# A change to a kernel

A Trainium2 kernel in raw Bass. Each change is traced through the code before it is run; then its result is given, and at the end why.

## The inputs

From the reference program:

~~~python
kernel_name = 'mk_gnn_ffn_d4_gnn_r16_832aa2'
~~~

The reference program's inputs, by name, type and shape:

~~~text
x: float32 [3125, 256]
src: int32 [50000]
dst: int32 [50000]
edge_type_16: int32 [50000]
edge_weight1: float32 [50000, 1]
L0_gnn_W1_l: float32 [256, 256]
L0_gnn_b1: float32 [256]
L0_gnn_W1_r: float32 [256, 256]
L0_gnn_W2_l: float32 [256, 256]
L0_gnn_b2: float32 [256]
L0_gnn_W2_r: float32 [256, 256]
L0_ffn_gamma: float32 [256]
L0_ffn_beta: float32 [256]
L0_ffn_Wr: float32 [256, 8]
L0_ffn_br: float32 [8]
L0_ffn_W1: float32 [8, 256, 512]
L0_ffn_b1: float32 [8, 512]
L0_ffn_W2: float32 [8, 512, 256]
L0_ffn_b2: float32 [8, 256]
L1_gnn_weight: float32 [8, 256, 256]
L1_gnn_w_comp: float32 [16, 8]
L1_gnn_h_bias: float32 [256]
L1_gnn_loop_weight: float32 [256, 256]
L1_ffn_gate_w: float32 [256, 8]
L1_ffn_gate_b: float32 [8]
L1_ffn_w1: float32 [8, 256, 1024]
L1_ffn_b1: float32 [8, 1024]
L1_ffn_w2: float32 [8, 1024, 256]
L1_ffn_b2: float32 [8, 256]
L2_gnn_W: float32 [256, 256]
L2_gnn_att: float32 [4, 128]
L2_ffn_Wg: float32 [256, 8]
L2_ffn_bg: float32 [8]
L2_ffn_W1: float32 [8, 256, 512]
L2_ffn_b1: float32 [8, 512]
L2_ffn_W2: float32 [8, 512, 256]
L2_ffn_b2: float32 [8, 256]
L3_gnn_W1: float32 [256, 256]
L3_gnn_al1: float32 [4, 64]
L3_gnn_ar1: float32 [4, 64]
L3_gnn_b1: float32 [256]
L3_gnn_W2: float32 [256, 256]
L3_gnn_al2: float32 [4, 64]
L3_gnn_ar2: float32 [4, 64]
L3_gnn_b2: float32 [256]
L3_ffn_sW1: float32 [256, 256]
L3_ffn_sb1: float32 [256]
L3_ffn_sW2: float32 [256, 128]
L3_ffn_sb2: float32 [128]
L3_ffn_sW3: float32 [128, 256]
L3_ffn_sb3: float32 [256]
L3_ffn_eW1: float32 [4, 256, 128]
L3_ffn_eb1: float32 [4, 128]
L3_ffn_eW2: float32 [4, 128, 64]
L3_ffn_eb2: float32 [4, 64]
L3_ffn_eW3: float32 [4, 64, 256]
L3_ffn_eb3: float32 [4, 256]
L3_ffn_gW: float32 [256, 4]
L3_ffn_gb: float32 [4]
~~~

## The kernel

This version passes the check below. Parts that the changes do not touch are left out, as marked.

~~~python
from contextlib import ExitStack
import concourse.bass as bass
from concourse import mybir
F32 = mybir.dt.float32
BF16 = mybir.dt.bfloat16
I32 = mybir.dt.int32
ALU = mybir.AluOpType
ACT = mybir.ActivationFunctionType
AX = mybir.AxisListType.X
P = 128
N = 3125
NT = -(-N // P)
NP = NT * P
TAIL = N - (NT - 1) * P
D = 256
KD = D // P
E = 50000
EP, EC = 125, 400
GS = 256
GC = GS // P
NG = (E - NT) // GS + NT
R = 16
NB = 8
HEADS = 4
HC = D // HEADS
TW = D + HEADS
U = 5
NI = NT // U
RING = 4
EPS = 1e-5
FAR = -1.0e30
FLT_MAX = 3.4028234663852886e38
assert EP * EC == E and NT % U == 0 and NG % RING == 0
class Stage:
    def __init__(self, nc, name):
        self.nc, self.name, self.sems, self.ctx = nc, name, [], ExitStack()
    def sb(self, name, shape, dt=F32):
        return self.ctx.enter_context(self.nc.sbuf_tensor(f"{self.name}_{name}", shape, dt))
    def ps(self, name, shape, dt=F32):
        return self.ctx.enter_context(self.nc.psum_tensor(f"{self.name}_{name}", shape, dt))
    def sem(self, name):
        self.sems.append(self.nc.alloc_semaphore(f"{self.name}_{name}"))
        return self.sems[-1]
    def block(self):
        return self.blocks.enter_context(self.nc.Block())
    def __enter__(self):
        self.blocks = ExitStack()
        return self
    def __exit__(self, *failed):
        self.blocks.close()
        self.nc.clear_and_free_semaphores(self.sems)
        self.nc.all_engine_barrier()
        self.ctx.close()
class Own:
    def __init__(self, eng, sem):
        self.eng, self.sem, self.total, self.base, self.n = eng, sem, 0, 0, 0
    def loop(self, i, per):
        self.total += self.n
        self.n, self.base, self.per = 0, self.total + i * per, per
    def end(self, count):
        assert self.n == self.per, (self.n, self.per)
        self.total += count * self.per
        self.base, self.n = self.total, 0
    def step(self, ins):
        ins.then_inc(self.sem, 1)
        self.n += 1
        self.eng.wait_ge(self.sem, self.base + self.n)
# ... lines 68 to 72 left out
    m.slots = nc.dram_tensor("slots", (NG * GS, 4), I32).ap()
# ... lines 74 to 87 left out
        hot = st.sb("hot", [EP, EC, NT])
# ... lines 89 to 106 left out
        block = st.block()
# ... lines 108 to 196 left out
        block = st.block()
# ... lines 198 to 214 left out
def norm(nc, m, name, source, table=None, scale_shift=None):
# ... lines 216 to 223 left out
        block = st.block()
# ... lines 225 to 266 left out
def over_tiles(nc, m, name, sources, weights, width, bias, epilogue, prologue=None, per=(1, 1), XT=None,
               transposed=(), store=None, scalar_step=None, extra=None):
    S = len(sources)
    K = S * KD
    with Stage(nc, name) as st:
        rows = st.sb("rows", [P, U, S * D])
# ... lines 273 to 275 left out
        turned = st.ps("turned", [P, 2, 512])
        total = st.ps("total", [P, 2, 512])
        own, loaded, rows_in, turned_in, cols_in, total_in, taken = (
            st.sem(n) for n in ("own", "loaded", "rows_in", "turned_in", "cols_in", "total_in", "taken"))
# ... lines 280 to 283 left out
        st.post, st.posted, st.stored = post, posted, stored
        block = st.block()
# ... lines 286 to 350 left out
        def _(pe):
# ... lines 352 to 357 left out
            def product(t, s):
# ... lines 359 to 379 left out
def flat(buf, t):
    return buf[:, bass.ds(t, 1), :].rearrange("p a d -> p (a d)")
# ... lines 382 to 385 left out
def over_edges(nc, m, name, table, column, weighted=False):
    width = D if weighted else TW
    with Stage(nc, name) as st:
        slot = st.sb("slot", [P, RING, GC, 4], I32)
        got = st.sb("got", [P, RING, GC, TW])
        hot = st.sb("hot", [P, RING, GC, P])
        agg = st.ps("agg", [P, RING, 512])
        slot_in = [st.sem(f"slot_in{s}") for s in range(RING)]
        rows_in = [st.sem(f"rows_in{s}") for s in range(RING)]
        own, hot_in, summed, added, turn, cleared = (st.sem(n) for n in ("own", "hot_in", "summed", "added", "turn", "cleared"))
        block = st.block()
        @block.sync
        def _(sp):
            slots = m.slots.rearrange("(c p) w -> p c w", p=P)
# ... lines 400 to 404 left out
        def _(gp):
            gp.wait_ge(cleared, 1)
            with gp.Fori(0, NG // RING) as i:
                for s in range(RING):
                    gp.wait_ge(slot_in[s], i * 16 + 16)
                    gp.sem_inc(turn)
                    for k in range(GC):
                        gp.indirect_dma_start(out=got[:, s, k, 0:D], out_offset=None, in_=table,
                                              in_offset=bass.IndirectOffsetOnAxis(ap=slot[:, s, k, column:column + 1], axis=0)
                                              ).then_inc(rows_in[s], 16)
        @block.vector
        def _(v):
# ... lines 417 to 421 left out
            with v.Fori(0, NG // RING) as i:
                window = []
# ... lines 424 to 475 left out
def gates(nc, m, name, experts, kind):
    with Stage(nc, name) as st:
        shape = [P, NT, experts]
        iota = st.sb("iota", [P, experts])
# ... lines 480 to 482 left out
        own, counted, asked, raised = (st.sem(n) for n in ("own", "counted", "asked", "raised"))
        block = st.block()
# ... lines 485 to 490 left out
        def _(v):
            me = Own(v, own)
            def spread(ap):
                return ap.unsqueeze(2).broadcast_to(shape)
            def exp():
                v.sem_inc(asked)
                asks[0] += 1
                v.wait_ge(raised, asks[0])
# ... lines 499 to 537 left out
def add_biases(nc, m, name, biases, gated=None):
    count = sum(b.shape[0] for b in biases)
    with Stage(nc, name) as st:
        b = st.sb("b", [count, D])
        gate = st.sb("gate", [P, U, count])
        turned = st.ps("turned", [P, U, P])
        total = st.ps("total", [P, U, 512])
        cold = st.sb("cold", [count, U, P])
        own, loaded, gate_in, turned_in, cold_in, total_in = (
            st.sem(n) for n in ("own", "loaded", "gate_in", "turned_in", "cold_in", "total_in"))
        block = st.block()
        @block.sync
        def _(sp):
            at = 0
# ... lines 552 to 580 left out
def bias_columns(nc, m, name, vectors, out):
    count = sum(x.shape[0] * x.shape[1] // P for x in vectors)
    with Stage(nc, name) as st:
        rows = st.sb("rows", [count, P])
        turned = st.ps("turned", [P, count])
        loaded, turned_in, copied = st.sem("loaded"), st.sem("turned_in"), st.sem("copied")
        block = st.block()
        @block.sync
        def _(sp):
            at = 0
# ... lines 591 to 603 left out
def experts_over_all(nc, m, name, w1, w2):
    count, _, H = w1.shape
    MB = H // P
    WIDE = U * P
    HALF = WIDE // 2
# ... lines 609 to 611 left out
    with Stage(nc, name) as st:
# ... lines 613 to 621 left out
        block = st.block()
# ... lines 623 to 631 left out
        def _(pe):
            def first(i, n):
# ... lines 634 to 636 left out
                for q in range(MB * 2):
                    mb, half = divmod(q, 2)
                    c = (i * UNITS + n) * MB * 2 + q
                    at = sp * WIDE + half * HALF
# ... lines 641 to 662 left out
        def _(a):
            a.sem_inc(act_in, HB)
            a.sem_inc(out_in, 2 * U)
            with a.Fori(0, count // RINGE) as i:
                for n in range(UNITS):
# ... lines 668 to 672 left out
                    for q in range(MB * 2):
                        mb, half = divmod(q, 2)
                        a.wait_ge(hid_in, (i * UNITS + n) * MB * 2 + q + 1)
                        nc.scalar.activation(act[:, n % 2, mb, half * HALF:(half + 1) * HALF], hid[:, q % HB, 0:HALF], ACT.Gelu,
                                             bias=b1s[:, n // NI, mb:mb + 1]).then_inc(act_in, 1)
# ... lines 678 to 693 left out
def relations(nc, m, name, bases, comp, table):
    PAIRS = R // 2
    BANKS = 4
    with Stage(nc, name) as st:
# ... lines 698 to 700 left out
        rows = st.sb("rows", [P, U, D])
        cols = st.sb("cols", [P, U, KD, P])
        outs = st.sb("outs", [P, U, R, D])
        turned = st.ps("turned", [P, 2, 512])
        total = st.ps("total", [P, BANKS, 512])
        own, loaded, mixed, rows_in, turned_in, cols_in, total_in, by_act, by_dve = (
            st.sem(n) for n in ("own", "loaded", "mixed", "rows_in", "turned_in", "cols_in", "total_in", "by_act", "by_dve"))
        outs_free, stored = st.sem("outs_free"), [st.sem(f"stored{s}") for s in range(U)]
        block = st.block()
# ... lines 710 to 750 left out
        def _(a):
            with a.Fori(0, NI) as i:
# ... lines 753 to 756 left out
                for s in range(U):
# ... lines 758 to 761 left out
                    for j in range(0, PAIRS, 2):
                        a.wait_ge(total_in, t * PAIRS + j + 1)
                        nc.scalar.copy(outs[:, s, 2 * j:2 * j + 2, :].rearrange("p r d -> p (r d)"), total[:, j % BANKS, :]).then_inc(by_act, 1)
        @block.tensor
        def _(pe):
            pe.wait_ge(mixed, 1)
            def turn(t, s):
                pe.wait_ge(rows_in, t + 1)
# ... lines 770 to 773 left out
                ins.then_inc(turned_in, 1)
            def product(t, s):
# ... lines 776 to 796 left out
        me.step(v.scalar_tensor_tensor(out=flat(m.X, t), in0=tmp[:, s, :], scalar=0.0, in1=flat(m.X, t), op0=ALU.max, op1=ALU.add))
    return epilogue
def take_places(nc, m, name, capacity, room):
    EX = 8
    with Stage(nc, name) as st:
        shape = [P, NT, EX]
        hot, ahead, excl = (st.sb(n, shape) for n in ("hot", "ahead", "excl"))
        zeros = st.sb("zeros", [P, NT])
        iota_e, node = st.sb("iota_e", [P, EX]), st.sb("node", [P, NT])
        pos, expert, kept, lost, rowf, spare = (st.sb(n, [P, NT]) for n in ("pos", "expert", "kept", "lost", "rowf", "spare"))
        sums = st.ps("sums", [P, 2, 512])
        own, counted, asked, summed = (st.sem(n) for n in ("own", "counted", "asked", "summed"))
        block = st.block()
# ... lines 810 to 816 left out
        def _(pe):
            pe.wait_ge(asked, 1)
            nc.tensor.matmul(sums[:, 0, 0:NT * EX], m.earlier[:, :], hot[:, :, :].rearrange("p t e -> p (t e)"), start=True, stop=True)
            nc.tensor.matmul(sums[:, 1, 0:NT * EX], m.ones[:, :], hot[:, :, :].rearrange("p t e -> p (t e)"), start=True, stop=True).then_inc(summed, 1)
# ... lines 821 to 853 left out
def clear_rows(nc, name, table, count):
    with Stage(nc, name) as st:
        per = count // P
        zeros = st.sb("zeros", [P, per * D])
        made, out = st.sem("made"), st.sem("out")
        block = st.block()
# ... lines 860 to 863 left out
        def _(sp):
            sp.wait_ge(made, 1)
            sp.dma_start(table[0:count, :].rearrange("(p t) d -> p (t d)", p=P), zeros[:, :]).then_inc(out, 16)
            sp.wait_ge(out, 16)
def experts_with_room(nc, m, name, taken_rows, made_rows, w1, w2, b2, room):
    count, _, H = w1.shape
    MB = H // P
    RT = room // P
    B = 2
    HB, YB = 3, 2
    with Stage(nc, name) as st:
        rows = st.sb("rows", [P, B, RT, D])
# ... lines 876 to 882 left out
        turned = st.ps("turned", [P, KD, 512])
        hid = st.ps("hid", [P, HB, 512])
        out = st.ps("out", [P, YB, 512])
        w_in = [st.sem(f"w_in{u}") for u in range(B)]
        stored = [st.sem(f"stored{u}") for u in range(B)]
        own, outs_free, done, turned_in, cols_in, hid_in, act_in, out_in, out_taken = (
            st.sem(n) for n in ("own", "outs_free", "done", "turned_in", "cols_in", "hid_in", "act_in", "out_in", "out_taken"))
        block = st.block()
        @block.sync
        def _(sp):
            def load(e, u):
                sp.wait_ge(done, e + 1)
                sp.dma_start(rows[:, u, :, :], taken_rows[bass.ds(e * room, room), :].rearrange("(t p) d -> p t d", p=P)).then_inc(w_in[u], 16)
                sp.dma_start(w1s[:, u, :, :], w1[bass.ds(e, 1)].rearrange("a (k p) h -> p (a k) h", p=P)).then_inc(w_in[u], 16)
                sp.dma_start(w2s[:, u, :, :], w2[bass.ds(e, 1)].rearrange("a (k p) d -> p (a k) d", p=P)).then_inc(w_in[u], 16)
                sp.dma_start(b2s[:, u, :], b2[bass.ds(e, 1), :]).then_inc(w_in[u], 16)
# ... lines 899 to 902 left out
        def _(gp):
            with gp.Fori(0, count // B) as i:
                for u in range(B):
                    e = i * B + u
                    gp.wait_ge(out_taken, YB + e * RT + RT)
                    gp.dma_start(made_rows[bass.ds(e * room, room), :].rearrange("(t p) d -> p t d", p=P), outs[:, u, :, :]).then_inc(stored[u], 16)
# ... lines 909 to 911 left out
        def _(pe):
            with pe.Fori(0, count // B) as i:
                for u in range(B):
# ... lines 915 to 919 left out
                    ins.then_inc(turned_in, 1)
# ... lines 921 to 935 left out
        def _(a):
            a.sem_inc(act_in, HB - 1)
            with a.Fori(0, count // B) as i:
                for u in range(B):
                    e = i * B + u
                    nc.scalar.copy(b1s[:, u, :], m.B1[:, bass.ds(e * MB, MB)]).then_inc(own, 1)
                    a.wait_ge(own, e + 1)
                    a.wait_ge(turned_in, e + 1)
                    nc.scalar.copy(cols[:, u, :, :].rearrange("p k n -> p (k n)"), turned[:, :, 0:room].rearrange("p k n -> p (k n)")).then_inc(cols_in, 1)
                    for mb in range(MB):
                        a.wait_ge(hid_in, e * MB + mb + 1)
                        nc.scalar.activation(act[:, u, mb, :], hid[:, mb % HB, 0:room], ACT.Relu, bias=b1s[:, u, mb:mb + 1]).then_inc(act_in, 1)
        @block.vector
        def _(v):
            v.sem_inc(out_taken, YB)
            v.sem_inc(done, B)
            v.sem_inc(outs_free, B)
            with v.Fori(0, count // B) as i:
                for u in range(B):
                    v.wait_ge(outs_free, i * B + u + 1)
                    for j in range(RT):
                        v.wait_ge(out_in, (i * B + u) * RT + j + 1)
                        v.tensor_copy(outs[:, u, j, :], out[:, j % YB, 0:D]).then_inc(out_taken, 1)
                    v.sem_inc(done)
def gather_back(nc, m, name, rows):
    LIMIT = 10000.0
    with Stage(nc, name) as st:
        idx = st.sb("idx", [P, U], I32)
        got = st.sb("got", [P, U, D])
        val, mask, low = st.sb("val", [P, U, D]), st.sb("mask", [P, U, D]), st.sb("low", [P, U, D])
        own, staged, got_in, turn = (st.sem(n) for n in ("own", "staged", "got_in", "turn"))
        block = st.block()
        @block.gpsimd
        def _(gp):
            with gp.Fori(0, NI) as i:
                gp.wait_ge(staged, i + 1)
                gp.sem_inc(turn)
                for s in range(U):
                    gp.indirect_dma_start(out=got[:, s, :], out_offset=None, in_=rows,
                                          in_offset=bass.IndirectOffsetOnAxis(ap=idx[:, s:s + 1], axis=0)).then_inc(got_in, 16)
        @block.vector
        def _(v):
            me = Own(v, own)
            with v.Fori(0, NI) as i:
                v.tensor_copy(idx[:, :], m.GET[:, bass.ds(i * U, U)]).then_inc(staged, 1)
# ... lines 981 to 988 left out
                me.step(v.tensor_tensor(mask[:, :, :], got[:, :, :], mask[:, :, :], ALU.subtract))
                me.step(v.tensor_tensor(got[:, :, :], mask[:, :, :], mask[:, :, :], ALU.mult))
                me.step(v.tensor_scalar(got[:, :, :], got[:, :, :], -1.0, 1.0, ALU.mult, ALU.add))
                me.step(v.tensor_tensor(low[:, :, :], low[:, :, :], got[:, :, :], ALU.mult))
                me.step(v.scalar_tensor_tensor(out=low[:, :, :], in0=mask[:, :, :], scalar=LIMIT, in1=low[:, :, :], op0=ALU.mult, op1=ALU.add))
                x = m.X[:, bass.ds(i * U, U), :]
                me.step(v.tensor_tensor(x, x, low[:, :, :], ALU.add))
            me.end(NI)
class Spread:
    def __init__(self, st, vectors):
        self.vectors = vectors
        self.tile = st.sb("spread", [P, len(vectors), D])
        self.loaded = st.sem("spread_in")
    def load(self, dma):
        for k, vector in enumerate(self.vectors):
            out = self.tile[:, k, :]
            if len(vector.shape) == 2:
                out = out.rearrange("p (h c) -> p h c", h=HEADS)
            dma.dma_start(out, vector.partition_broadcast(P)).then_inc(self.loaded, 16)
    def wait(self, eng):
        eng.wait_ge(self.loaded, 16 * len(self.vectors))
def heads(buf, t):
    return buf[:, bass.ds(t, 1), :].rearrange("p a (h c) -> p (a h) c", h=HEADS)
def attention_terms(nc, m, name, weight, transposed, to_source, to_destination):
    kept = {}
    def extra(st):
        kept["spread"] = Spread(st, [to_source, to_destination])
        kept["product"] = st.sb("product", [P, HEADS, HC])
        return kept["spread"]
    def prologue(v, me):
        kept["spread"].wait(v)
        me.step(v.memset(m.STATE[:, :, :], FAR))
    def epilogue(v, me, t, s, total):
        here = bass.ds(t, 1)
        rows = heads(m.AGG, t)
        product = kept["product"][:, :, :]
        spread = kept["spread"].tile
        me.step(v.tensor_copy(rows[:, :, 0:HC], total.rearrange("p (h c) -> p h c", h=HEADS)))
# ... lines 1027 to 1204 stand in the diff
        weight, inverse = st.sb("weight", [P, NT, HEADS]), st.sb("inverse", [P, NT, HEADS])
        empty = st.sb("empty", [P, NT, HEADS])
        value = st.sb("value", [P, NT, D])
        low = st.sb("low", [P, 2, U, D])
        own, low_in, exp_in = st.sem("own"), st.sem("low_in"), st.sem("exp_in")
        block = st.block()
        @block.sync
        def _(sp):
            if spread:
                spread.load(sp)
        @block.vector
        def _(v):
            me = Own(v, own)
            sums_of_weights = m.AGG[:, :, :].rearrange("p t (h c) -> p t h c", h=HEADS)[:, :, :, HC]
            if bias is None:
                me.step(v.tensor_scalar(weight[:, :, :], sums_of_weights, 1e-16, None, ALU.add))
            else:
                me.step(v.tensor_scalar(empty[:, :, :], sums_of_weights, 0.0, None, ALU.is_le))
                me.step(v.tensor_tensor(weight[:, :, :], sums_of_weights, empty[:, :, :], ALU.add))
                spread.wait(v)
            me.step(v.reciprocal(inverse[:, :, :], weight[:, :, :]))
            def before(g):
                part = slice(g * U, (g + 1) * U)
                here = value[:, part, :]
                for t in range(g * U, (g + 1) * U):
                    ins = v.tensor_tensor(value[:, t, :].rearrange("p (h c) -> p h c", h=HEADS),
                                          m.AGG[:, t, :].rearrange("p (h c) -> p h c", h=HEADS)[:, :, 0:HC],
                                          inverse[:, t, :].unsqueeze(2).broadcast_to([P, HEADS, HC]), ALU.mult)
                me.step(ins)
                if residual is not None:
                    me.step(v.tensor_tensor(here, here, residual[:, part, :], ALU.add))
                if bias is not None:
                    me.step(v.tensor_tensor(here, here, spread.tile[:, 0:1, :].broadcast_to([P, U, D]), ALU.add))
                v.tensor_scalar(low[:, g % 2, :, :], here, 0.0, None, ALU.min).then_inc(low_in, 1)
            def after(g):
                part = slice(g * U, (g + 1) * U)
                here = value[:, part, :]
                v.wait_ge(exp_in, g + 1)
                me.step(v.scalar_tensor_tensor(out=here, in0=here, scalar=0.0, in1=low[:, g % 2, :, :], op0=ALU.max, op1=ALU.add))
                if add_to:
                    me.step(v.scalar_tensor_tensor(out=out[:, part, :], in0=here, scalar=-1.0, in1=out[:, part, :], op0=ALU.add, op1=ALU.add))
                else:
                    me.step(v.tensor_scalar(out[:, part, :], here, -1.0, None, ALU.add))
            for g in range(NI):
                before(g)
                if g:
                    after(g - 1)
            after(NI - 1)
        @block.scalar
        def _(a):
            for g in range(NI):
                a.wait_ge(low_in, g + 1)
                nc.scalar.activation(low[:, g % 2, :, :], low[:, g % 2, :, :], ACT.Exp).then_inc(exp_in, 1)
def store_rows(nc, name, rows, table):
    with Stage(nc, name) as st:
        out = st.sem("out")
        block = st.block()
        @block.sync
        def _(sp):
            sp.dma_start(table.rearrange("(t p) d -> p t d", p=P), rows[:, :, :]).then_inc(out, 16)
            sp.wait_ge(out, 16)
# ... lines 1266 to 1272 stand in the diff
        attention_out(nc, m, name + "_out", out, add_to, bias=bias, residual=residual)
def small_networks(nc, m, name, nets):
    WIDE = U * P
    HALF = WIDE // 2
    HB, YB = 4, 3
    with Stage(nc, name) as st:
        loaded = st.sem("loaded")
        tiles = []
        for j, (w1, w2, w3, _, _) in enumerate(nets):
            h1, h2 = w1.shape[1], w2.shape[1]
            tiles.append((st.sb(f"w1_{j}", [P, KD, h1]), st.sb(f"w2_{j}", [P, h1 // P, h2]), st.sb(f"w3_{j}", [h2, D]), h1 // P, h2))
        act1 = st.sb("act1", [P, 2, 2, WIDE])
        act2 = st.sb("act2", [P, 2, WIDE])
        hid = st.ps("hid", [P, HB, 512])
        out = st.ps("out", [P, YB, 512])
        hid_in, act_in, out_in, out_taken = (st.sem(n) for n in ("hid_in", "act_in", "out_in", "out_taken"))
        J = len(nets)
        units = [(j, layer, mb, half) for j in range(J) for layer in (1, 2)
                 for mb in range(tiles[j][3] if layer == 1 else 1) for half in range(2)]
        UN = len(units)
        ends = {(j, layer): max(n for n, u in enumerate(units) if u[:2] == (j, layer)) + 1 for j in range(J) for layer in (1, 2)}
        block = st.block()
# ... lines 1295 to 1301 left out
        def _(pe):
            pe.wait_ge(loaded, 48 * J)
            def hidden(i, n):
# ... lines 1305 to 1308 left out
                if layer == 1:
                    for k in range(KD):
                        ins = nc.tensor.matmul(bank, t1[:, k, mb * P:(mb + 1) * P], m.XT[:, k, bass.ds(i * WIDE + half * HALF, HALF)],
# ... lines 1312 to 1333 left out
        def _(a):
            a.sem_inc(act_in, HB - 2)
            a.sem_inc(out_in, 2 * U)
            with a.Fori(0, NI) as i:
                for n, (j, layer, mb, half) in enumerate(units):
                    h2 = tiles[j][4]
                    a.wait_ge(hid_in, i * UN + n + 1)
                    if layer == 1:
                        nc.scalar.activation(act1[:, j % 2, mb, half * HALF:(half + 1) * HALF], hid[:, n % HB, 0:HALF], ACT.Relu,
                                             bias=m.B1[:, nets[j][3] + mb:nets[j][3] + mb + 1]).then_inc(act_in, 1)
                    else:
                        a.wait_ge(out_in, 2 * U + (i * J + j - 1) * U if not (j == 0) else (i * J + 1) * U)
                        nc.scalar.activation(act2[0:h2, j % 2, half * HALF:(half + 1) * HALF], hid[0:h2, n % HB, 0:HALF], ACT.Relu,
                                             bias=m.B1[0:h2, nets[j][4]:nets[j][4] + 1]).then_inc(act_in, 1)
        @block.vector
        def _(v):
            v.sem_inc(out_taken, YB)
            with v.Fori(0, NI) as i:
                for j in range(J):
                    for s in range(U):
# ... lines 1354 to 1357 left out
                        v.scalar_tensor_tensor(out=x, in0=out[:, (j * U + s) % YB, 0:D], scalar=m.GATE[:, bass.ds(t, 1), j:j + 1].rearrange("p a d -> p (a d)"),
                                               in1=x, op0=ALU.mult, op1=ALU.add).then_inc(out_taken, 1)
def whole_gate(nc, m, name, column):
    with Stage(nc, name) as st:
        block = st.block()
# ... lines 1363 to 1365 left out
def narrow_columns(nc, m, name, vectors, out, at):
    count, width = vectors.shape
    with Stage(nc, name) as st:
        rows = st.sb("rows", [count, width])
        turned = st.ps("turned", [width, count])
        loaded, turned_in = st.sem("loaded"), st.sem("turned_in")
        block = st.block()
        @block.sync
        def _(sp):
            sp.dma_start(rows[:, :], vectors).then_inc(loaded, 16)
        @block.tensor
        def _(pe):
            pe.wait_ge(loaded, 16)
            nc.tensor.transpose(turned[:, :], rows[:, :], m.ident[0:count, 0:count]).then_inc(turned_in, 1)
        @block.vector
        def _(v):
            v.wait_ge(turned_in, 1)
            v.tensor_copy(out[0:width, at:at + count], turned[:, :])
class Memory:
    def __init__(self, nc, ctx):
        def sb(name, shape, dt=F32):
            return ctx.enter_context(nc.sbuf_tensor(name, shape, dt))
        self.X = sb("X", [P, NT, D])
        self.XN = sb("XN", [P, NT, D])
        self.window = sb("window", [1, NG], I32)
        self.ident = sb("ident", [P, P])
        self.earlier = sb("earlier", [P, P])
        self.ones = sb("ones", [P, P])
        self.iota = sb("iota", [P, P])
# ... lines 1395 to 1397 left out
    def buffer(self, ctx, name, shape, dt=F32):
        self.uses += 1
        return ctx.enter_context(self.nc.sbuf_tensor(f"{name}_{self.uses}", shape, dt))
# ... lines 1401 to 1417 left out
def capacity_layer(nc, m, name, a):
# ... lines 1419 to 1421 left out
    taken = nc.dram_tensor("taken_rows", (EX * room + NP, D), F32).ap()
# ... lines 1423 to 1463 left out
def program(nc, a, out):
    with ExitStack() as ctx:
        m = Memory(nc, ctx)
        rows = nc.dram_tensor("rows_table", (NP, D), F32).ap()
# ... lines 1468 to 1497 left out
        for k, (out_, add_to, residual) in enumerate(((m.XN, False, None), (m.X, True, m.XN))):
            n = str(k + 1)
            attention_layer(nc, m, "gat" + n, wide, a["L3_gnn_W" + n], False, a["L3_gnn_al" + n], a["L3_gnn_ar" + n],
                            out_, add_to, bias=a["L3_gnn_b" + n], residual=residual)
        small_layer(nc, m, "ffn3", a)
        with Stage(nc, "end") as st:
            stored = st.sem("stored")
# ... lines 1505 to 1524 left out
~~~

## The check

Each version is built for the chip and then run in the instruction-level simulator with its race detector on. The run must end, and the outputs must be finite and agree with the reference within bounds. A version can fail by a data race, a semaphore race, a deadlock, NaN or inf, wrong values, a read of memory that it has not written, or a refusal by the build. The simulator fills memory that was never written with NaN and refuses most reads of bytes that still belong to an earlier tile. The race detector takes semaphore waits and drains, with what follows from them, as order. Queue order serves between TensorE's matmuls and transposes, except in the row-tile case below; on another engine it does not order a compute instruction's write after an earlier compute instruction's read, whatever the distance. It also counts as data races, when nothing orders them, two engines on one PSUM bank and 32-partition quadrant, reads included; two matmuls from different row tiles of one tiling mode into one bank and quadrant; and two Pool instructions in which different Q7 cores both read or both write the same 16 partitions, the cores being counted from each operand's start partition. A wait on an engine's compute instruction covers its earlier compute instructions. Most reads of SBUF or PSUM bytes last written under another tensor's name are refused, padding included.

## Change 1, to the kernel above

~~~diff
--- before.py
+++ after.py
@@ -1027,178 +1027,224 @@
         me.step(v.tensor_tensor(product, rows[:, :, 0:HC], spread[:, 0, :].rearrange("p (h c) -> p h c", h=HEADS), ALU.mult))
         me.step(v.tensor_reduce(rows[:, :, HC], product, AX, ALU.add))
         me.step(v.tensor_tensor(product, rows[:, :, 0:HC], spread[:, 1, :].rearrange("p (h c) -> p h c", h=HEADS), ALU.mult))
-        me.step(v.tensor_reduce(m.STATE[:, here, HEADS:2 * HEADS].rearrange("p a d -> p (a d)"), product, AX, ALU.add))
+        me.step(v.tensor_reduce(m.STATE[:, here, 0:HEADS].rearrange("p a d -> p (a d)"), product, AX, ALU.add))
     over_tiles(nc, m, name, [from_xn(m)], [weight], D, None, epilogue, prologue=prologue, per=(1, 5),
                transposed=(0,) if transposed else (), extra=extra)
 def attention_over_edges(nc, m, name, table):
-    STATE = 3 * HEADS
     HW = HC + 1
-    with Stage(nc, name) as st:
-        slot = st.sb("slot", [P, RING, GC, 4], I32)
-        got = st.sb("got", [P, RING, GC, TW])
-        hot = st.sb("hot", [P, RING, GC, P])
-        cold = st.sb("cold", [P, RING, GC, P])
-        away = st.sb("away", [P, RING, GC * P])
-        spare = st.sb("spare", [P, HEADS, GC * P])
-        now = st.sb("now", [P, RING, STATE])
-        shift = st.sb("shift", [P, RING, HEADS])
-        raised = st.sb("raised", [P, RING, HEADS])
-        drop = st.sb("drop", [P, RING, HEADS])
-        factor = st.sb("factor", [P, RING, HEADS])
-        score = st.sb("score", [P, RING, GC, HEADS])
-        score2 = st.sb("score2", [P, RING, GC, HEADS])
+    B, Q = 5, 4
+    G, C = B * Q, B * GC
+    with Stage(nc, name) as st:
+        slot = st.sb("slot", [P, Q, C, 4], I32)
+        got = st.sb("got", [P, Q, C, TW])
+        hot = st.sb("hot", [P, Q, C, P])
+        cold = st.sb("cold", [P, 2, C, P])
+        away = st.sb("away", [P, 2, B, GC * P])
+        spare = st.sb("spare", [P, 2, HEADS, GC * P])
+        most = st.sb("most", [P, 2, B, HEADS])
+        now = st.sb("now", [P, 2, B, 2 * HEADS])
+        before = st.sb("before", [P, 2, B, HEADS])
+        drop = st.sb("drop", [P, 2, B, HEADS])
+        factor = st.sb("factor", [P, 2, B, HEADS])
+        score = st.sb("score", [P, 2, C, HEADS])
+        score2 = st.sb("score2", [P, 2, C, HEADS])
         far = st.sb("far", [P, 1])
         turned = st.ps("turned", [P, 512])
         lines = st.ps("lines", [P, 2, HEADS, GC * P])
         found_bank = st.ps("found", [P, 512])
-        found = found_bank[:, 0:RING * GC * 2 * HEADS].rearrange("p (s k j) -> p s k j", s=RING, k=GC)
+        found = found_bank[:, 0:C * 2 * HEADS].rearrange("p (k j) -> p k j", k=C)
         agg = st.ps("agg", [P, 2, 512])
-        slot_in = [st.sem(f"slot_in{s}") for s in range(RING)]
-        rows_in = [st.sem(f"rows_in{s}") for s in range(RING)]
+        slot_in = [st.sem(f"slot_in{q}") for q in range(Q)]
+        rows_in = [st.sem(f"rows_in{q}") for q in range(Q)]
         own, hot_in, summed, added, turn, cleared, turned_in, away_in = (
             st.sem(n) for n in ("own", "hot_in", "summed", "added", "turn", "cleared", "turned_in", "away_in"))
-        lines_in, raised_in, factor_in, found_in, scored, exps, scaled = (
-            st.sem(n) for n in ("lines_in", "raised_in", "factor_in", "found_in", "scored", "exps", "scaled"))
-        block = st.block()
+        lines_in, maxed, raised_in, factor_in, found_in, scored, exps, scaled = (
+            st.sem(n) for n in ("lines_in", "maxed", "raised_in", "factor_in", "found_in", "scored", "exps", "scaled"))
+        block = st.block()
+        def terms(q):
+            return got[:, q, :, :].rearrange("p k (h c) -> p k h c", h=HEADS)[:, :, :, HC]
         @block.sync
         def _(sp):
             slots = m.slots.rearrange("(c p) w -> p c w", p=P)
-            with sp.Fori(0, NG // RING) as i:
-                for s in range(RING):
-                    sp.wait_ge(added, i * RING + s + 1)
-                    sp.dma_start(slot[:, s, :, :], slots[:, bass.ds((i * RING + s) * GC, GC), :]).then_inc(slot_in[s], 16)
+            with sp.Fori(0, NG // G) as i:
+                for q in range(Q):
+                    sp.wait_ge(added, i * G + (q + 1) * B)
+                    sp.dma_start(slot[:, q, :, :], slots[:, bass.ds((i * Q + q) * C, C), :]).then_inc(slot_in[q], 16)
         @block.gpsimd
         def _(gp):
-            with gp.Fori(0, NG // RING) as i:
-                for s in range(RING):
-                    gp.wait_ge(slot_in[s], i * 16 + 16)
+            with gp.Fori(0, NG // G) as i:
+                for q in range(Q):
+                    gp.wait_ge(slot_in[q], i * 16 + 16)
                     gp.sem_inc(turn)
-                    for k in range(GC):
-                        gp.indirect_dma_start(out=got[:, s, k, :], out_offset=None, in_=table,
-                                              in_offset=bass.IndirectOffsetOnAxis(ap=slot[:, s, k, 0:1], axis=0)
-                                              ).then_inc(rows_in[s], 16)
+                    for k in range(C):
+                        gp.indirect_dma_start(out=got[:, q, k, :], out_offset=None, in_=table,
+                                              in_offset=bass.IndirectOffsetOnAxis(ap=slot[:, q, k, 0:1], axis=0)
+                                              ).then_inc(rows_in[q], 16)
         @block.vector
         def _(v):
             me = Own(v, own)
             me.step(v.memset(m.AGG[:, :, :], 0.0))
             me.step(v.memset(far[:, :], FAR))
             v.sem_inc(cleared)
-            v.sem_inc(added, RING)
-            with v.Fori(0, NG // RING) as i:
-                me.loop(i, RING * 11)
-                window = []
-                for s in range(RING):
-                    v.wait_ge(slot_in[s], i * 16 + 16)
-                    for k in range(GC):
-                        ins = v.tensor_scalar(hot[:, s, k, :], m.iota[:, :], slot[:, s, k, 2:3].bitcast(F32), None, ALU.is_equal)
-                    ins.then_inc(hot_in, 1)
-                    window.append(v.value_load(m.window[0:1, bass.ds(i * RING + s, 1)], min_val=0, max_val=NT - 1))
-                def raise_shift(s):
-                    g = i * RING + s
-                    cur = now[:, s, :]
-                    state = flat(m.STATE, window[s])
-                    me.step(v.tensor_copy(cur, state))
+            v.sem_inc(added, G)
+            v.sem_inc(maxed, 2)
+            with v.Fori(0, NG // G) as i:
+                me.loop(i, Q * (B + 8))
+                windows = {}
+                def make_hot(q):
+                    v.wait_ge(slot_in[q], i * 16 + 16)
+                    places = slot[:, q, :, 2:3].bitcast(F32)
+                    v.tensor_tensor(hot[:, q, :, :], m.iota[:, :].unsqueeze(1).broadcast_to([P, C, P]),
+                                    places.broadcast_to([P, C, P]), ALU.is_equal).then_inc(hot_in, 1)
+                    windows[q] = [v.value_load(m.window[0:1, bass.ds(i * G + q * B + s, 1)], min_val=0, max_val=NT - 1) for s in range(B)]
+                def largest(q, s):
+                    g = i * G + q * B + s
+                    w = (q * B + s) % 2
                     v.wait_ge(lines_in, g + 1)
                     v.wait_ge(away_in, g + 1)
+                    v.wait_ge(maxed, g + 1)
                     v.sem_inc(turn)
                     for h in range(HEADS):
-                        ins = v.tensor_tensor_reduce(out=spare[:, h, :], in0=away[:, s, :], in1=lines[:, s % 2, h, :], scale=1.0,
-                                                     scalar=cur[:, h:h + 1], op0=ALU.add, op1=ALU.max, accum_out=raised[:, s, h:h + 1])
+                        ins = v.tensor_tensor_reduce(out=spare[:, w, h, :], in0=away[:, q % 2, s, :], in1=lines[:, w, h, :], scale=1.0,
+                                                     scalar=FAR, op0=ALU.add, op1=ALU.max, accum_out=most[:, q % 2, s, h:h + 1])
+                    ins.then_inc(maxed, 1)
+                def raise_shifts(q):
+                    v.wait_ge(maxed, i * G + (q + 1) * B + 2)
+                    u = q % 2
+                    for s in range(B):
+                        ins = v.tensor_tensor(most[:, u, s, :], most[:, u, s, :], flat(m.STATE, windows[q][s])[:, 0:HEADS], ALU.add)
                     me.step(ins)
-                    me.step(v.tensor_tensor(shift[:, s, :], raised[:, s, :], cur[:, HEADS:2 * HEADS], ALU.add))
-                    me.step(v.scalar_tensor_tensor(out=shift[:, s, :], in0=shift[:, s, :], scalar=0.2, in1=shift[:, s, :], op0=ALU.mult, op1=ALU.max))
-                    v.tensor_copy(cur[:, 0:HEADS], raised[:, s, :])
-                    me.step(v.tensor_tensor(drop[:, s, :], cur[:, 2 * HEADS:STATE], shift[:, s, :], ALU.subtract))
-                    me.step(v.tensor_copy(cur[:, 2 * HEADS:STATE], shift[:, s, :]))
+                    me.step(v.scalar_tensor_tensor(out=most[:, u, :, :], in0=most[:, u, :, :], scalar=0.2, in1=most[:, u, :, :], op0=ALU.mult, op1=ALU.max))
+                    for s in range(B):
+                        state = flat(m.STATE, windows[q][s])
+                        v.tensor_copy(before[:, u, s, :], state[:, HEADS:2 * HEADS])
+                        me.step(v.tensor_tensor(state[:, HEADS:2 * HEADS], state[:, HEADS:2 * HEADS], most[:, u, s, :], ALU.max))
+                        ins = v.tensor_copy(now[:, u, s, :], state)
+                    me.step(ins)
                     v.sem_inc(raised_in)
-                    me.step(v.tensor_copy(state, cur))
-                def scores(s):
-                    g = i * RING + s
-                    v.wait_ge(found_in, g + 1)
-                    z = found[:, s, :, :]
-                    terms = got[:, s, :, :].rearrange("p k (h c) -> p k h c", h=HEADS)[:, :, :, HC]
-                    me.step(v.tensor_tensor(score[:, s, :, :], terms, z[:, :, 0:HEADS], ALU.add))
-                    me.step(v.scalar_tensor_tensor(out=score2[:, s, :, :], in0=score[:, s, :, :], scalar=0.2,
-                                                   in1=score[:, s, :, :], op0=ALU.mult, op1=ALU.max))
-                    me.step(v.tensor_tensor(score[:, s, :, :], score2[:, s, :, :], z[:, :, HEADS:2 * HEADS], ALU.subtract))
-                    me.step(v.tensor_scalar(score2[:, s, :, :], score[:, s, :, :], 0.0, None, ALU.min))
+                    me.step(v.tensor_tensor(drop[:, u, :, :], before[:, u, :, :], now[:, u, :, HEADS:2 * HEADS], ALU.subtract))
+                    v.sem_inc(raised_in)
+                def scores(q):
+                    v.wait_ge(found_in, i * Q + q + 1)
+                    u = q % 2
+                    me.step(v.tensor_tensor(score[:, u, :, :], terms(q), found[:, :, 0:HEADS], ALU.add))
+                    me.step(v.scalar_tensor_tensor(out=score2[:, u, :, :], in0=score[:, u, :, :], scalar=0.2,
+                                                   in1=score[:, u, :, :], op0=ALU.mult, op1=ALU.max))
+                    me.step(v.tensor_tensor(score[:, u, :, :], score2[:, u, :, :], found[:, :, HEADS:2 * HEADS], ALU.subtract))
+                    me.step(v.tensor_scalar(score2[:, u, :, :], score[:, u, :, :], 0.0, None, ALU.min))
                     v.sem_inc(scored)
-                def scale(s):
-                    v.wait_ge(exps, i * RING + s + 1)
-                    rows = got[:, s, :, :].rearrange("p k (h c) -> p (k h) c", h=HEADS)
-                    v.tensor_tensor(rows[:, :, 0:HC], rows[:, :, 0:HC], rows[:, :, HC:HW].broadcast_to([P, GC * HEADS, HC]), ALU.mult).then_inc(scaled, 1)
-                def add(s):
-                    g = i * RING + s
+                def scale(q):
+                    v.wait_ge(exps, i * Q + q + 1)
+                    for s in range(B):
+                        rows = got[:, q, s * GC:(s + 1) * GC, :].rearrange("p k (h c) -> p (k h) c", h=HEADS)
+                        v.tensor_tensor(rows[:, :, 0:HC], rows[:, :, 0:HC], rows[:, :, HC:HW].broadcast_to([P, GC * HEADS, HC]), ALU.mult).then_inc(scaled, 1)
+                def add(q, s):
+                    g = i * G + q * B + s
+                    if s == 0:
+                        v.wait_ge(factor_in, i * Q + q + 1)
                     v.wait_ge(summed, g + 1)
-                    v.wait_ge(factor_in, g + 1)
-                    rows = heads(m.AGG, window[s])
+                    v.wait_ge(added, g + G)
+                    rows = heads(m.AGG, windows[q][s])
                     for h in range(HEADS):
-                        ins = v.scalar_tensor_tensor(out=rows[:, h, :], in0=rows[:, h, :], scalar=factor[:, s, h:h + 1],
-                                                     in1=agg[:, s % 2, h * HW:(h + 1) * HW], op0=ALU.mult, op1=ALU.add)
+                        ins = v.scalar_tensor_tensor(out=rows[:, h, :], in0=rows[:, h, :], scalar=factor[:, q % 2, s, h:h + 1],
+                                                     in1=agg[:, (q * B + s) % 2, h * HW:(h + 1) * HW], op0=ALU.mult, op1=ALU.add)
                     ins.then_inc(added, 1)
-                    v.wait_ge(added, RING + g + 1)
-                for step, s in ((raise_shift, 0), (raise_shift, 1), (scores, 0), (raise_shift, 2), (scale, 0), (scores, 1), (add, 0),
-                                (raise_shift, 3), (scale, 1), (scores, 2), (add, 1), (scale, 2), (scores, 3), (add, 2), (scale, 3), (add, 3)):
-                    step(s)
-            me.end(NG // RING)
+                make_hot(0)
+                for q in range(Q):
+                    largest(q, 0)
+                    largest(q, 1)
+                    if q:
+                        add(q - 1, 0)
+                    if q + 1 < Q:
+                        make_hot(q + 1)
+                    for s in range(2, B):
+                        largest(q, s)
+                        if q and s + 1 < B:
+                            add(q - 1, s - 1)
+                    raise_shifts(q)
+                    if q:
+                        add(q - 1, B - 2)
+                    scores(q)
+                    if q:
+                        add(q - 1, B - 1)
+                    scale(q)
+                for s in range(B):
+                    add(Q - 1, s)
+            me.end(NG // G)
         @block.scalar
         def _(a):
             a.wait_ge(cleared, 1)
-            with a.Fori(0, NG // RING) as i:
-                def factors(s):
-                    a.wait_ge(raised_in, i * RING + s + 1)
-                    nc.scalar.activation(factor[:, s, :], drop[:, s, :], ACT.Exp).then_inc(factor_in, 1)
-                def exp(s):
-                    a.wait_ge(scored, i * RING + s + 1)
-                    terms = got[:, s, :, :].rearrange("p k (h c) -> p k h c", h=HEADS)[:, :, :, HC]
-                    nc.scalar.activation(terms, score2[:, s, :, :], ACT.Exp).then_inc(exps, 1)
-                for s in range(RING):
-                    a.wait_ge(turned_in, i * RING + s + 1)
-                    nc.scalar.copy(cold[:, s, :, :].rearrange("p k n -> p (k n)"), turned[:, 0:GC * P])
-                    nc.scalar.activation(away[:, s, :], turned[:, 0:GC * P], ACT.Identity, bias=far[:, 0:1], scale=-FAR).then_inc(away_in, 1)
-                for step, s in ((factors, 0), (factors, 1), (exp, 0), (factors, 2), (exp, 1), (factors, 3), (exp, 2), (exp, 3)):
-                    step(s)
+            with a.Fori(0, NG // G) as i:
+                def turn_in(q):
+                    for s in range(B):
+                        a.wait_ge(turned_in, i * G + q * B + s + 1)
+                        nc.scalar.copy(cold[:, q % 2, s * GC:(s + 1) * GC, :].rearrange("p k n -> p (k n)"), turned[:, 0:GC * P])
+                        nc.scalar.activation(away[:, q % 2, s, :], turned[:, 0:GC * P], ACT.Identity, bias=far[:, 0:1], scale=-FAR).then_inc(away_in, 1)
+                turn_in(0)
+                for q in range(Q):
+                    if q + 1 < Q:
+                        turn_in(q + 1)
+                    a.wait_ge(raised_in, 2 * (i * Q + q) + 2)
+                    nc.scalar.activation(factor[:, q % 2, :, :], drop[:, q % 2, :, :], ACT.Exp).then_inc(factor_in, 1)
+                    a.wait_ge(scored, i * Q + q + 1)
+                    nc.scalar.activation(terms(q), score2[:, q % 2, :, :], ACT.Exp).then_inc(exps, 1)
         @block.tensor
         def _(pe):
-            with pe.Fori(0, NG // RING) as i:
-                def turn_hot(s):
-                    g = i * RING + s
-                    pe.wait_ge(hot_in, g + 1)
-                    if s:
+            with pe.Fori(0, NG // G) as i:
+                def turn_hot(q, s):
+                    g = i * G + q * B + s
+                    if s == 0:
+                        pe.wait_ge(hot_in, i * Q + q + 1)
+                    if q or s:
                         pe.wait_ge(away_in, g)
                     for k in range(GC):
-                        ins = nc.tensor.transpose(turned[:, k * P:(k + 1) * P], hot[:, s, k, :], m.ident[:, :])
+                        ins = nc.tensor.transpose(turned[:, k * P:(k + 1) * P], hot[:, q, s * GC + k, :], m.ident[:, :])
                     ins.then_inc(turned_in, 1)
-                def spread(s):
-                    g = i * RING + s
-                    pe.wait_ge(rows_in[s], i * 16 * GC + 16 * GC)
-                    if s >= 2:
-                        pe.wait_ge(raised_in, g - 1)
+                def spread(q, s):
+                    g = i * G + q * B + s
+                    if s == 0:
+                        pe.wait_ge(rows_in[q], i * 16 * C + 16 * C)
+                    pe.wait_ge(maxed, g + 1)
                     for h in range(HEADS):
                         for k in range(GC):
                             at = h * HW + HC
-                            ins = nc.tensor.transpose(lines[:, s % 2, h, k * P:(k + 1) * P],
-                                                      got[:, s, k, at:at + 1].broadcast_to([P, P]), m.ident[:, :])
+                            ins = nc.tensor.transpose(lines[:, (q * B + s) % 2, h, k * P:(k + 1) * P],
+                                                      got[:, q, s * GC + k, at:at + 1].broadcast_to([P, P]), m.ident[:, :])
                     ins.then_inc(lines_in, 1)
-                def find(s):
-                    g = i * RING + s
-                    pe.wait_ge(raised_in, g + 1)
-                    pe.wait_ge(away_in, g + 1)
-                    if s:
-                        pe.wait_ge(scored, g)
+                def find(q):
+                    pe.wait_ge(raised_in, 2 * (i * Q + q) + 1)
+                    pe.wait_ge(away_in, i * G + (q + 1) * B)
+                    for k in range(C):
+                        ins = nc.tensor.matmul(found[:, k, :], cold[:, q % 2, k, :], now[:, q % 2, k // GC, :], start=True, stop=True)
+                    ins.then_inc(found_in, 1)
+                def total(q, s):
+                    g = i * G + q * B + s
+                    pe.wait_ge(scaled, g + 1)
+                    pe.wait_ge(added, g + G - 1)
                     for k in range(GC):
-                        ins = nc.tensor.matmul(found[:, s, k, :], cold[:, s, k, :], now[:, s, HEADS:STATE], start=True, stop=True)
-                    ins.then_inc(found_in, 1)
-                def total(s):
-                    g = i * RING + s
-                    pe.wait_ge(scaled, g + 1)
-                    pe.wait_ge(added, RING - 1 + g if s >= 2 else RING + i * RING)
-                    for k in range(GC):
-                        ins = nc.tensor.matmul(agg[:, s % 2, 0:TW], hot[:, s, k, :], got[:, s, k, :], start=(k == 0), stop=(k == GC - 1))
+                        ins = nc.tensor.matmul(agg[:, (q * B + s) % 2, 0:TW], hot[:, q, s * GC + k, :], got[:, q, s * GC + k, :],
+                                               start=(k == 0), stop=(k == GC - 1))
                     ins.then_inc(summed, 1)
-                for step, s in ((turn_hot, 0), (turn_hot, 1), (turn_hot, 2), (turn_hot, 3), (spread, 0), (spread, 1), (find, 0),
-                                (spread, 2), (find, 1), (total, 0), (spread, 3), (find, 2), (total, 1), (find, 3), (total, 2), (total, 3)):
-                    step(s)
+                for s in range(B):
+                    turn_hot(0, s)
+                for q in range(Q):
+                    spread(q, 0)
+                    spread(q, 1)
+                    if q:
+                        total(q - 1, 0)
+                        total(q - 1, 1)
+                    for s in range(2, B):
+                        if q + 1 < Q:
+                            turn_hot(q + 1, s - 2)
+                        spread(q, s)
+                        if q:
+                            total(q - 1, s)
+                    if q + 1 < Q:
+                        turn_hot(q + 1, B - 2)
+                        turn_hot(q + 1, B - 1)
+                    find(q)
+                for s in range(B):
+                    total(Q - 1, s)
 def attention_out(nc, m, name, out, add_to, bias=None, residual=None):
     with Stage(nc, name) as st:
         spread = Spread(st, [bias]) if bias is not None else None
@@ -1266,7 +1312,7 @@
 def attention_layer(nc, m, name, wide, weight, transposed, to_source, to_destination, out, add_to, bias=None, residual=None):
     with ExitStack() as held:
         m.AGG = m.buffer(held, "AGG", [P, NT, TW])
-        m.STATE = m.buffer(held, "STATE", [P, NT, 3 * HEADS])
+        m.STATE = m.buffer(held, "STATE", [P, NT, 2 * HEADS])
         attention_terms(nc, m, name + "_terms", weight, transposed, to_source, to_destination)
         store_rows(nc, name + "_table", m.AGG, wide)
         attention_over_edges(nc, m, name + "_edges", wide)
~~~

### Trace

1. The diff, in order.
 - `attention_terms`: the destination term now goes to `STATE[:, here, 0:HEADS]` rather than columns 4 to 7.
 - Constants: `B, Q = 5, 4`, so G = 20 and C = 10.
 - Buffers: `slot`, `got` and `hot` are indexed by q; `cold`, `away`, `spare`, `most`, `now`, `before`, `drop`, `factor` and the scores have two halves. `found` is 80 columns of one bank.
 - Semaphores: `maxed` is new, and `slot_in` and `rows_in` are per q.
 - sync and gpsimd: one load and ten gathers per batch.
 - vector: `raise_shift` is split into `largest` and `raise_shifts`; `make_hot`, `scores`, `scale` and `add` are batched.
 - scalar and tensor: `turn_in`, factors, exp, `turn_hot`, `spread`, `find` and `total` are re-ordered.
 - `attention_layer`: `STATE` has 8 columns instead of 12.

2. Counts. NT = 25 and NG = 49975 // 256 + 25 = 195 + 25 = 220. 220 / 20 = 11 trips exactly. Group g = 20i + 5q + s has chunks 2g and 2g+1, and the load begins at (4i+q)·10 = 2(20i+5q), so groups and windows agree. Steps per batch: `raise_shifts` has 1 + 1 + 5 + 1 + 1 = 9 and `scores` 4, so 13 = B + 8, which matches `me.loop(i, Q * (B + 8))`.

3. Space. `got` 41600, `hot` 20480, `cold` 10240, `away` 10240, `spare` 8192 and small ones come to about 93 KB per partition. With X, XN, AGG and constants of about 81 KB this is 174 KB; the other persistent buffers are in left-out lines, so the total cannot be closed. PSUM: `turned` 1 bank, `lines` 8192 bytes or 4 banks, `found` 1, `agg` 2, exactly 8.

4. Values. `away` is 1e30·hot - 1e30, so 0 or -1e30. `most` starts from FAR, takes the largest source term, adds the destination term, then leaky. Is a per-group leaky followed by a running max the same as leaky of the running max? Leaky is monotone, so yes. A node without edges gets -2e29 after the leaky; `before - now` is then -8e29 or 0, and exp gives 0 or 1 against a zero sum. No NaN arises.

5. Tensor and scalar on `turned`. `turn_hot` waits `away_in >= g` unless q = s = 0. For trip 1, g = 20, the previous trip's `find(3)` already waited `away_in` at 0·20 + 4·5 = 20. Closed by that line in `find`.

6. `lines`: each half is two banks. `spread` g waits `maxed >= g + 1`; with the initial 2 this means `largest` 0 to g-2 are complete. Group 0 needs 1, group 2 needs 3, so the reader of the same half is done, and the other half is in other banks.

7. `found`: does `find(q)` write while `scores(q-1)` reads? `find` waits `raised_in >= 2(4i+q) + 1`, raised after stepped `scores(q-1)` in vector's stream. Each `start=True` matmul has its own columns and accumulates nothing later. `now[q % 2]` is rewritten two batches on, after `scores(q)` has waited `found_in`.

8. Deadlock. At q = 1, tensor does `spread(1,0)`, `spread(1,1)`, `total(0,0)`, `total(0,1)`. `total` g waits `added >= g + 19`, met by the initial 20 plus adds up to g-2. `total(0,2)` needs `add(0,0)`, which vector issues after `largest(1,1)`; that needs `spread(1,1)`, ahead of it. `turn_hot(2,0)` needs `make_hot(2)`, issued just after `add(0,0)`, and its slots need only the previous trip's adds. At q = 3 there is no `make_hot`. In trip 10 the pattern is the same. No cycle appears.

9. `cold` and `away`: `turn_in(q+1)` reuses the halves of q-1. Scalar has by then waited `scored` for q-1, which follows `found_in` and the completed `largest` of q-1. `factor`: scalar waits for the second `raised_in` of q, which is after `add(q-1,0)` waited `added >= g + G`, that is, all adds of q-2. `drop` is protected by the `factor_in` wait in `add`.

10. `raise_shifts` against itself. The loop over s does:
 `v.tensor_copy(before[:, u, s, :], state[:, HEADS:2 * HEADS])`
 `me.step(v.tensor_tensor(state[:, HEADS:2 * HEADS], state[:, HEADS:2 * HEADS], most[:, u, s, :], ALU.max))`
 The copy reads columns 4 to 7 of the window's state; the next instruction writes those same columns. Is there a wait between them? The copy has no `then_inc`, and `me.step` puts its wait after the max, not before it. The preceding waits (the leaky step, or the previous s's step) lie before the copy. Both are Vector instructions, and on this engine queue order does not order a write after an earlier read. For trip 0, q = 0, s = 0, with window w0, the read and write of `STATE[:, w0, 4:8]` are unordered. The same holds for every s, q and trip. The Trainium skill's VectorE page likewise says that the gap between two Vector operations is a start-to-start one and not a visibility fence.

11. The removed code did not have this pair: `me.step(v.tensor_copy(cur, state))` waited on the copy, and the write-back `me.step(v.tensor_copy(state, cur))` came after further steps. A second unordered pair can follow: `ins = v.tensor_copy(now[:, u, s, :], state)` is not waited on before the max of s+1, which writes the same state columns whenever neighbouring groups share a window. Groups per window average 220 / 25, so this is common.

12. Remaining places. `scale` changes distinct rows in place and `total` waits for `scaled`. `add` reads the old row and waits for the preceding add through `added`. `hot` and `got` of batch q are refilled only after the previous trip's adds of q. Twenty `value_load` results per trip raise register use; the Trainium skill does not say where the limit is, so nothing rests on it.

13. Weighing. Arithmetic, counts, banks and waits between engines hold. The pair in step 10 has no order on any schedule and is met in the first batch of the first attention layer. Numbers would probably come out right, so the race detector is the expected first failure: a data race on `STATE`.

Verdict before the run: it fails with a data race (chance of passing: 6 in 100).

### Result

The version failed with a data race.

~~~text
RaceCondition: Single-core race (core 0)
WRITE(STATE_18) without proper synchronization with prior op READ(STATE_18) which is DVE instruction #3949, but this WRITE is only synchronized with DVE instructions through #3948.
Prior Instruction I-9181 : DVE TensorCopy wait:S[gat0_edges_own]>=R[DVE_tmp_9178] out=[dt.float32@gat0_edges_now_set:[[80, 128], [1, 8]]] in=[dt.float32@STATE_18_set:R[DVE_tmp_9131][[200, 128], [1, 8]]] 
Current Instruction I-9189 : DVE TensorTensor out=[dt.float32@STATE_18_set:R[DVE_tmp_9187][[200, 128], [1, 4]]] in=[dt.float32@STATE_18_set:R[DVE_tmp_9187][[200, 128], [1, 4]], dt.float32@gat0_edges_most_set+4:[[40, 128], [1, 4]]] op=AluOpType.max  update:S[gat0_edges_own]++1
~~~

## Trying a fix

Step 11 found this pair: prior I-9181 reads eight columns of `STATE_18` into `now`, and I-9189, the max of s = 1 (`most_set+4`), writes four. DVE #3949 is uncovered; #3948 is covered. Both copies need waits, step 10's `before` copy included.

~~~diff
--- before.py
+++ after.py
@@ -1090,5 +1090,5 @@
             v.sem_inc(maxed, 2)
             with v.Fori(0, NG // G) as i:
-                me.loop(i, Q * (B + 8))
+                me.loop(i, Q * (3 * B + 7))
                 windows = {}
                 def make_hot(q):
@@ -1118,8 +1118,7 @@
                     for s in range(B):
                         state = flat(m.STATE, windows[q][s])
-                        v.tensor_copy(before[:, u, s, :], state[:, HEADS:2 * HEADS])
+                        me.step(v.tensor_copy(before[:, u, s, :], state[:, HEADS:2 * HEADS]))
                         me.step(v.tensor_tensor(state[:, HEADS:2 * HEADS], state[:, HEADS:2 * HEADS], most[:, u, s, :], ALU.max))
-                        ins = v.tensor_copy(now[:, u, s, :], state)
-                    me.step(ins)
+                        me.step(v.tensor_copy(now[:, u, s, :], state))
                     v.sem_inc(raised_in)
                     me.step(v.tensor_tensor(drop[:, u, :, :], before[:, u, :, :], now[:, u, :, HEADS:2 * HEADS], ALU.subtract))
~~~

Each copy from `STATE` is now waited on before the next max can write, within a group and between groups sharing a window. `raise_shifts` has 1 + 1 + 15 + 1 = 18 steps and `scores` 4, so 22 per batch equals 3B + 7. The waits concern Vector's own semaphore and cannot close a cycle; no buffer grows. The remaining risk is a second fault that the first stop hid, since the run ended early in the first attention layer. Chance of passing: 83 in 100.

The patched version passed the check.

The run confirms that no reported race is left with both copies stepped and 22 steps per batch; the patched version was not run on a chip. The patch cures the fault by real order. "Both copies need waits" is too strong: for s below 4, the wait on the next `before` copy would also cover `now`.

## Why change 1 failed

The rule is in the check's text: outside TensorE, queue order does not order a compute instruction's write after an earlier compute instruction's read. Before the change, waits after the copies out of `STATE` gave that order ahead of the write-back. Harm on a chip is unclear: the Trainium skill's VectorE page measures stale read-after-write between neighbouring operations, which is a different hazard from this write-after-read.

The trace in hindsight. Step 11 names the reported pair; step 10 supplies the rule.

Step 13 rests its verdict on the other pair: "The pair in step 10 has no order on any schedule and is met in the first batch". The `before` copy against the max of the same s is unordered by the printed code too, yet was not the pair reported; the message does not show why.

The patched version orders both pairs, since both copies are stepped. Step 3's space total rested on left-out lines, though the program did build.

To carry over. When code on an engine other than TensorE is changed so that single steps lose their waits, check that a wait or a drain, or what follows from them, orders each read of a buffer before the next write of the same bytes, including the next pass where two passes may pick the same window.
